# A change to a kernel

A Trainium2 kernel in Tile for eight cores. Each change is traced through the code before it is run; then its result is given, and at the end why.

## The inputs

From the reference program:

~~~python
kernel_name = 'mk_recurrent_d1_jaxref_r4_8e75fa'
~~~

The reference program's inputs, by name, type and shape, before any split over the cores:

~~~text
L0_attn_x: bfloat16 [8, 1024, 256]
L0_attn_Wq: bfloat16 [256, 256]
L0_attn_Wk: bfloat16 [256, 256]
L0_attn_Wv: bfloat16 [256, 256]
L0_attn_Wo: bfloat16 [256, 256]
L0_attn_rel_emb: bfloat16 [32, 16]
L0_ffn_router_weight: bfloat16 [8, 256]
L0_ffn_gate_up_proj: bfloat16 [8, 512, 256]
L0_ffn_down_proj: bfloat16 [8, 256, 256]
~~~

## The kernel

This version passes the check below. Lines that stand in the diff are not repeated here, as marked.

~~~python
import numpy as np
import ml_dtypes
from math import log
import concourse.bass as bass
from concourse import mybir
F32 = mybir.dt.float32
BF = mybir.dt.bfloat16
I32 = mybir.dt.int32
U32 = mybir.dt.uint32
ACT = mybir.ActivationFunctionType
ALU = mybir.AluOpType
AX = mybir.AxisListType
BFN = ml_dtypes.bfloat16
S, D, H, HD, E, F = 1024, 256, 16, 16, 8, 256
NT = S // 128
NSL = 23
RW = 258
MESH = ("core_a", "core_b", "hbm")
GROUP = [list(range(8))]
def input_shard_spec():
    return {
        "L0_attn_x": (MESH, None, None),
        "L0_ffn_gate_up_proj": (MESH, None, None),
        "L0_ffn_down_proj": (MESH, None, None),
    }
def _rope_table():
    inv = 1.0 / 10000.0 ** (np.arange(0, HD, 2, dtype=np.float32) / HD)
    fr = np.outer(np.arange(S, dtype=np.float32), inv)
    emb = np.concatenate([fr, fr], -1)
    blk = np.concatenate([np.cos(emb).T, np.sin(emb).T], 0)
    return np.tile(blk, (4, 1)).astype(np.float32)
def _buckets():
    rp = np.arange(256)
    large = 16 + (np.log(np.maximum(rp.astype(np.float32), 1.0) / np.float32(16)) / np.float32(log(8)) * np.float32(16)).astype(np.int32)
    return np.where(rp < 16, rp, np.minimum(large, 31))
def _bias_onehot():
    b = _buckets()
    o = np.zeros((33, 384), np.float32)
    for j in range(383):
        d = j - 127
        if d < 0:
            o[32, j] = 1.0
        else:
            o[b[d], j] += 1.0
            o[31, j] -= 1.0
    return o
def _dupsum():
    r = np.arange(128)
    return ((r[:, None] // 32 == r[None] // 32) & (r[:, None] % 16 == r[None] % 16)).astype(np.float32)
def _bf_consts():
    i = np.eye(128, dtype=np.float32)
    u = np.triu(np.ones((128, 128), np.float32), 1)
    return np.concatenate([i, i[::-1], _dupsum(), u, np.ones((128, 128), np.float32)], 1).astype(BFN)
def _row_ids():
    t = np.arange(NT)[None, :, None] * 128 + np.arange(128)[:, None, None]
    return (t + 1024 * np.arange(2)[None, None, :]).astype(np.int32)
def _small_consts():
    e = np.arange(8, dtype=np.float32)
    t = np.arange(24, dtype=np.float32)
    return np.tile(np.concatenate([e, t])[None], (128, 1)).astype(np.float32)
def kernel(tc, ins, outs):
    nc = tc.nc
    x = ins["L0_attn_x"]
    out = outs[0]
    c_bf = nc.inline_tensor(_bf_consts(), name="c_bf")
    c_rope = nc.inline_tensor(_rope_table(), name="c_rope")
    c_oh = nc.inline_tensor(_bias_onehot().astype(BFN), name="c_bias_onehot")
    c_rid = nc.inline_tensor(_row_ids().reshape(128, 16), name="c_rid")
    c_sm = nc.inline_tensor(_small_consts(), name="c_small")
# ... lines 70 to 82 stand in the diff
            return t if dt == F32 else t[:].bitcast(BF)
        xb = kp.tile([128, NT, D], BF, name="xb")
        xr = x[0].rearrange("(t p) d -> p t d", p=128)
        cbf = cp.tile([128, 640], BF, name="cbf")
        ident, flip, dup, utri, ones = (cbf[:, i * 128:(i + 1) * 128] for i in range(5))
        wraw = {}
        for nm in ("Wq", "Wk", "Wv", "Wo"):
            wraw[nm] = cp.tile([128, 2, D], BF, name="w_" + nm)
        def loadw(eng, nm):
            eng.dma_start(out=wraw[nm][:], in_=ins["L0_attn_" + nm][:, :].rearrange("(b p) n -> p b n", p=128))
        gu = cp.tile([128, 4, D], BF, name="gu")
        dn = cp.tile([128, 2, F], BF, name="dn")
        rw = cp.tile([E, D], BF, name="rw")
        rope = [cp.tile([128, 512], F32, name="rope%d" % n) for n in range(2)]
        oh = cp.tile([33, 384], BF, name="oh")
        rel = cp.tile([33, H], BF, name="rel")
        sm = cp.tile([128, 32], F32, name="sm")
        rid = cp.tile([128, 16], I32, name="rid")
# ... lines 101 to 141 stand in the diff
            rstd = tp.tile([128, 4], F32, name="rstd%d" % hf, bufs=1)
            for i in range(4):
                nc.vector.bn_stats(st[:, i, :], xb[:, 4 * hf + i, :])
# ... lines 145 to 277 stand in the diff
                for j in range(4):
# ... lines 279 to 391 stand in the diff
            cc.remote_dma_broadcast_einops(yall[:], ymine[:].rearrange("p t d -> p (t d)"), remote_sem=recv, repeat="R p f -> S p R f")
            cc.wait_inc(recv, 16, acquire=[yall[:]])
        nc.sync.dma_start(out=out[:, :, :].rearrange("r (t p) d -> p r t d", p=128), in_=yall[:].rearrange("p r (t d) -> p r t d", t=NT))
~~~

## The check

Each version is built for the chip and then run in the instruction-level simulator with its race detector on. The run must end, and the outputs must be finite and agree with the reference within bounds. A version can fail by a data race, a semaphore race, a deadlock, NaN or inf, wrong values, a read of memory that it has not written, or a refusal by the build. The simulator fills memory that was never written with NaN and refuses most reads of bytes that still belong to an earlier tile. Tile gives a tile its slot at its first write; tiles of one tag take their slots in the order in which the code first writes them, while other ready work may be reordered; a deadlock over slots is found when the kernel is built. The race detector takes semaphore waits and drains, with what follows from them, as order. Queue order serves between TensorE's matmuls and transposes, except in the row-tile case below; on another engine it does not order a compute instruction's write after an earlier compute instruction's read, whatever the distance. It also counts as data races, when nothing orders them, two engines on one PSUM bank and 32-partition quadrant, reads included; two matmuls from different row tiles of one tiling mode into one bank and quadrant; and two Pool instructions in which different Q7 cores both read or both write the same 16 partitions, the cores being counted from each operand's start partition. A wait on an engine's compute instruction covers its earlier compute instructions. Most reads of SBUF or PSUM bytes last written under another tensor's name are refused, padding included.

## Change 1, to the kernel above

~~~diff
--- before.py
+++ after.py
@@ -70,13 +70,15 @@
     eb_dram = nc.dram_tensor("eb_scratch", [16, 384], BF)
     xg_d = nc.dram_tensor("xg_scratch", [NSL * 128, RW], BF)
     y_d = nc.dram_tensor("y_scratch", [2 * S, D], BF)
+    PE, AC, DV, PO, SP = (mybir.EngineType.PE, mybir.EngineType.Activation, mybir.EngineType.DVE, mybir.EngineType.Pool, mybir.EngineType.SP)
     with (
         tc.sbuf_pool(name="const", bufs=1) as cp,
         tc.sbuf_pool(name="keep", bufs=1) as kp,
         tc.sbuf_pool(name="tmp", bufs=2) as tp,
         tc.psum_pool(name="psS", bufs=2) as pS,
-        tc.psum_pool(name="psA", bufs=2) as pA,
-        tc.psum_pool(name="psM", bufs=2) as pM,
+        tc.psum_pool(name="psA", bufs=1) as pA,
+        tc.psum_pool(name="psM", bufs=3) as pM,
+        tc.manual_schedule(engines={PE, AC, DV, PO, SP}),
     ):
         def misc(dt=F32):
             t = pM.tile([128, 512], F32, tag="m")
@@ -101,41 +103,55 @@
         fill = cp.tile([128, RW], BF, name="fill")
         xn = kp.tile([128, NT, 2, RW], BF, name="xn")
         KZ = [[kp.tile([128, 4, 512], BF, name="KZ%d%d" % (g, n)) for n in range(2)] for g in range(4)]
-        nc.vector.memset(rel[:], -30000.0)
-        nc.gpsimd.memset(fill[:], 2.0)
-        nc.sync.dma_start(out=xb[:, 0:4, :], in_=xr[:, 0:4, :])
-        nc.scalar.dma_start(out=cbf[:], in_=c_bf[:, :])
-        nc.scalar.dma_start(out=xb[:, 4:8, :], in_=xr[:, 4:8, :])
-        loadw(nc.sync, "Wq")
-        loadw(nc.scalar, "Wk")
-        nc.sync.dma_start(out=rw[:], in_=ins["L0_ffn_router_weight"][:, :])
-        nc.scalar.dma_start(out=rel[0:32, :], in_=ins["L0_attn_rel_emb"][:, :])
-        nc.sync.dma_start(out=rope[0][:], in_=c_rope[:, 0:512])
-        nc.scalar.dma_start(out=oh[:], in_=c_oh[:, :])
-        nc.scalar.dma_start(out=gu[:], in_=ins["L0_ffn_gate_up_proj"][0].rearrange("(b p) d -> p b d", p=128))
-        nc.sync.dma_start(out=dn[:], in_=ins["L0_ffn_down_proj"][0].rearrange("(b p) d -> p b d", p=128))
-        loadw(nc.scalar, "Wv")
-        nc.sync.dma_start(out=sm[:], in_=c_sm[:, :])
-        nc.scalar.dma_start(out=rid[:], in_=c_rid[:, :])
-        nc.sync.dma_start(out=rope[1][:], in_=c_rope[:, 512:1024])
-        nc.scalar.dma_start(out=xg_d[:, :].rearrange("(s p) d -> p s d", p=128), in_=fill[:].unsqueeze(1).to_broadcast([128, NSL, RW]))
-        loadw(nc.sync, "Wo")
-        for n in range(2):
-            for g in range(4):
-                nc.vector.memset(KZ[g][n][:], 0.0)
-        for t in range(NT):
-            nc.gpsimd.tensor_copy(xn[:, t, :, 256:258].bitcast(I32), rid[:, 2 * t:2 * t + 2].unsqueeze(2))
         xnT = [kp.tile([128, 2, 512], BF, name="xnT%d" % n) for n in range(2)]
+        xnR = [kp.tile([128, 2, 512], BF, name="xnR%d" % n) for n in range(2)]
         QT = [[kp.tile([128, 512], BF, name="QT%d%d" % (g, n)) for n in range(2)] for g in range(4)]
         VA = [kp.tile([128, H, 17], BF, name="VA%d" % t) for t in range(NT)]
         EB = [kp.tile([128, 4, 256], BF, name="EB%d" % g) for g in range(4)]
         wall = kp.tile([128, 8, 1536], BF, name="wall", tag="big")
+        wmine = kp.tile([128, 1536], BF, name="wmine")
         G = [kp.tile([128, D], F32, name="G%d" % t) for t in range(NT)]
         ctx = [kp.tile([128, 2, D], BF, name="ctx%d" % i) for i in range(4)]
         ymine = kp.tile([128, NT, D], BF, name="ymine")
-        mh = tp.tile([128, NT], F32, name="mh", bufs=1)
+        yy = kp.tile([128, 2, NT, D], BF, name="yy")
+        mh = kp.tile([128, NT], F32, name="mh")
+        nc.vector.memset(rel[:], -30000.0)
         nc.gpsimd.memset(mh[:], -0.5)
-        for hf in range(2):
+        nc.gpsimd.memset(fill[:], 2.0)
+        nc.sync.dma_start(out=xb[:, 0:4, :], in_=xr[:, 0:4, :])
+        nc.scalar.dma_start(out=cbf[:], in_=c_bf[:, :])
+        loadw(nc.sync, "Wq")
+        loadw(nc.scalar, "Wk")
+        nc.sync.dma_start(out=rel[0:32, :], in_=ins["L0_attn_rel_emb"][:, :])
+        nc.scalar.dma_start(out=oh[:], in_=c_oh[:, :])
+        nc.scalar.dma_start(out=xb[:, 4:8, :], in_=xr[:, 4:8, :])
+        nc.sync.dma_start(out=rope[0][:], in_=c_rope[:, 0:512])
+        loadw(nc.scalar, "Wv")
+        nc.sync.dma_start(out=rw[:], in_=ins["L0_ffn_router_weight"][:, :])
+        nc.sync.dma_start(out=gu[:], in_=ins["L0_ffn_gate_up_proj"][0].rearrange("(b p) d -> p b d", p=128))
+        nc.sync.dma_start(out=dn[:], in_=ins["L0_ffn_down_proj"][0].rearrange("(b p) d -> p b d", p=128))
+        nc.sync.dma_start(out=sm[:], in_=c_sm[:, :])
+        nc.sync.dma_start(out=rid[:], in_=c_rid[:, :])
+        nc.sync.dma_start(out=xg_d[:, :].rearrange("(s p) d -> p s d", p=128), in_=fill[:].unsqueeze(1).to_broadcast([128, NSL, RW]))
+        nc.vector.memset(KZ[0][0][:], 0.0)
+        nc.vector.memset(KZ[1][0][:], 0.0)
+        nc.gpsimd.memset(KZ[2][0][:].bitcast(F32), 0.0)
+        nc.gpsimd.memset(KZ[3][0][:].bitcast(F32), 0.0)
+        pb = misc()
+        nc.tensor.matmul(pb[0:16, 0:384], lhsT=rel[:], rhs=oh[:], start=True, stop=True)
+        eb0 = tp.tile([16, 384], BF, name="eb0", bufs=1)
+        nc.scalar.activation(eb0[:], pb[0:16, 0:384], ACT.Exp)
+        nc.scalar.dma_start(out=eb_dram[:, :], in_=eb0[:])
+        def padded(nm):
+            wp = cp.tile([128, 2, H, 4, 8], BF, name="p_" + nm)
+            wv = wraw[nm][:].rearrange("p b (h u e) -> p b h u e", h=H, u=2)
+            for b in range(2):
+                nc.gpsimd.tensor_copy(wp[:, b, :, 0:2, :], wv[:, b])
+                nc.gpsimd.tensor_scalar(wp[:, b, :, 2, :], wv[:, b, :, 1, :], -1.0, 0.0, ALU.mult, ALU.add)
+                nc.gpsimd.tensor_copy(wp[:, b, :, 3, :], wv[:, b, :, 0, :])
+            return wp[:].rearrange("p b h u e -> p b (h u e)")
+        lnt = {}
+        def ln_stats(hf):
             st = tp.tile([128, 4, 6], F32, name="st%d" % hf, bufs=1)
             mv = tp.tile([128, 4, 2], F32, name="mv%d" % hf, bufs=1)
             ve = tp.tile([128, 4], F32, name="ve%d" % hf, bufs=1)
@@ -145,133 +161,31 @@
                 nc.vector.bn_aggr(mv[:, i, :], st[:, i, :])
             nc.vector.tensor_scalar(ve[:], mv[:, :, 1], 1e-5, None, ALU.add)
             nc.gpsimd.tensor_tensor(rstd[:], ve[:], mh[:, 0:4], ALU.pow)
+            lnt[hf] = (mv, rstd)
+        def ln_apply(hf):
+            mv, rstd = lnt[hf]
             for i in range(4):
                 t = 4 * hf + i
                 nc.vector.tensor_scalar(xn[:, t, 0, 0:256], xb[:, t, :], mv[:, i, 0:1], rstd[:, i:i + 1], ALU.subtract, ALU.mult)
-                nc.scalar.copy(xn[:, t, 1, 0:256], xn[:, t, 0, 0:256])
             for db in range(2):
                 px = misc(BF)
                 for i in range(4):
                     nc.tensor.transpose(px[:, i * 128:(i + 1) * 128], xn[:, 4 * hf + i, 0, db * 128:(db + 1) * 128], ident)
                 nc.vector.tensor_copy(xnT[hf][:, db, :], px[:, 0:512])
-        prt = misc(BF)
-        rwT = tp.tile([128, 2, E], BF, name="rwT", bufs=1)
-        for b in range(2):
-            nc.tensor.transpose(prt[:, b * 8:b * 8 + 8], rw[:, b * 128:(b + 1) * 128], ident[0:8, 0:8])
-        nc.vector.tensor_copy(rwT[:], prt[:, 0:16].rearrange("p (b e) -> p b e", b=2))
-        plg = misc()
-        for t in range(NT):
-            for b in range(2):
-                nc.tensor.matmul(plg[:, t * 8:t * 8 + 8], lhsT=xnT[t // 4][:, b, (t % 4) * 128:(t % 4) * 128 + 128], rhs=rwT[:, b, :], start=b == 0, stop=b == 1)
-        r1 = lambda shape, dt, nm: tp.tile(shape, dt, name=nm, bufs=1)
-        lg = r1([128, NT, E], F32, "lg")
-        nc.vector.tensor_copy(lg[:], plg[:, 0:64].rearrange("p (t e) -> p t e", t=NT))
-        srt = r1([128, NT, 8], F32, "srt")
-        ix = r1([128, NT, 8], U32, "ix")
-        for t in range(NT):
-            nc.vector.max(srt[:, t, :], lg[:, t, :])
-            nc.vector.max_index(ix[:, t, :], srt[:, t, :], lg[:, t, :])
-        ixf = r1([128, NT, 2], F32, "ixf")
-        nc.vector.tensor_copy(ixf[:], ix[:, :, 0:2])
-        pick = r1([128, NT, 2, E], BF, "pick")
-        nc.vector.tensor_tensor(pick[:].rearrange("p t k e -> p (t k) e"), ixf[:].rearrange("p t k -> p (t k)").unsqueeze(2).to_broadcast([128, 16, 8]),
-                                sm[:, 0:8].unsqueeze(1).to_broadcast([128, 16, 8]), ALU.is_equal)
-        both = r1([128, NT, E], BF, "both")
-        nc.vector.tensor_tensor(both[:], pick[:, :, 0, :], pick[:, :, 1, :], ALU.add)
-        prk = misc()
-        rk = prk[:, 0:72].rearrange("p (t e) -> p t e", e=8)
-        nc.tensor.matmul(rk[:, 0:8, :], lhsT=utri, rhs=both[:], start=True, stop=False, skip_group_check=True)
-        for t in range(NT):
-            nc.tensor.matmul(rk[:, t + 1:9, :], lhsT=ones, rhs=both[:, t, :].unsqueeze(1).to_broadcast([128, 8 - t, E]), start=False, stop=t == NT - 1, skip_group_check=True)
-        ni = r1([128, E], I32, "ni")
-        nc.vector.tensor_scalar(ni[:], rk[:, 8, :], 127.0, None, ALU.add)
-        ns = r1([128, E], I32, "ns")
-        nc.vector.tensor_scalar(ns[:], ni[:], 7, None, ALU.logical_shift_right)
-        nf = r1([128, E], F32, "nf")
-        nc.vector.tensor_copy(nf[:], ns[:])
-        one8 = r1([128, E], F32, "one8")
-        nc.gpsimd.memset(one8[:], 1.0)
-        end = r1([128, E], F32, "end")
-        nc.vector.tensor_tensor_scan(end[:], one8[:], nf[:], 0.0, ALU.mult, ALU.add)
-        beg = r1([128, E], F32, "beg")
-        nc.vector.tensor_tensor(beg[:], end[:], nf[:], ALU.subtract)
-        nc.vector.tensor_scalar(beg[:], beg[:], 128.0, None, ALU.mult)
-        slot = r1([128, NT, E], F32, "slot")
-        nc.vector.tensor_tensor(slot[:], rk[:, 0:8, :], beg[:].unsqueeze(1).to_broadcast([128, NT, E]), ALU.add)
-        sel = r1([128, NT, 2, E], F32, "sel")
-        nc.vector.tensor_tensor(sel[:], pick[:], slot[:].unsqueeze(2).to_broadcast([128, NT, 2, E]), ALU.mult)
-        sid = r1([128, NT, 2], F32, "sid")
-        nc.vector.tensor_reduce(sid[:], sel[:], AX.X, ALU.add)
-        sidx = r1([128, 16], U32, "sidx")
-        nc.vector.tensor_copy(sidx[:], sid[:].rearrange("p t k -> p (t k)"))
-        scat = []
-        for t in range(NT):
-            for k in range(2):
-                i = nc.gpsimd.indirect_dma_start(
-                    out=xg_d[:, :], out_offset=bass.IndirectOffsetOnAxis(ap=sidx[:, 2 * t + k:2 * t + k + 1], axis=0),
-                    in_=xn[:, t, k, :], in_offset=None)
-                for p in scat:
-                    tc.declare_no_dep(i.ins, p.ins, reason="slots are distinct")
-                scat.append(i)
-        cmpt = r1([128, 24, E], F32, "cmpt")
-        nc.vector.tensor_tensor(cmpt[:], end[:].unsqueeze(1).to_broadcast([128, 24, E]), sm[:, 8:32].unsqueeze(2).to_broadcast([128, 24, E]), ALU.is_le)
-        etf = r1([128, 24], F32, "etf")
-        nc.vector.tensor_reduce(etf[:], cmpt[:], AX.X, ALU.add)
-        eti = r1([128, 24], I32, "eti")
-        nc.vector.tensor_scalar(eti[:], etf[:], 7.0, None, ALU.min)
-        dd = r1([128, NT], F32, "dd")
-        nc.vector.tensor_tensor(dd[:], srt[:, :, 1], srt[:, :, 0], ALU.subtract)
-        ee = r1([128, NT], F32, "ee")
-        nc.scalar.activation(ee[:], dd[:], ACT.Exp)
-        wden = r1([128, NT], F32, "wden")
-        nc.vector.tensor_scalar(wden[:], ee[:], 2.0, 2.0, ALU.mult, ALU.add)
-        w1 = kp.tile([128, NT], F32, name="w1")
-        nc.vector.reciprocal(w1[:], wden[:])
-        w2 = kp.tile([128, NT], F32, name="w2")
-        nc.vector.tensor_tensor(w2[:], w1[:], ee[:], ALU.mult)
-        wmine = kp.tile([128, 1536], BF, name="wmine")
-        for db in range(2):
-            pt = misc(BF)
-            for fb in range(4):
-                nc.tensor.transpose(pt[:, fb * 128:(fb + 1) * 128], gu[:, fb, db * 128:(db + 1) * 128], ident)
-            nc.scalar.copy(wmine[:, db * 512:(db + 1) * 512], pt[:, 0:512])
-        pt = misc(BF)
-        for fb in range(2):
-            for hb in range(2):
-                nc.tensor.transpose(pt[:, fb * 256 + hb * 128: fb * 256 + hb * 128 + 128], dn[:, hb, fb * 128:(fb + 1) * 128], ident)
-        nc.scalar.copy(wmine[:, 1024:1536], pt[:, 0:512])
-        with tc.collective(replica_groups=GROUP, shared_outs=[wall[:]], sems=1) as cc:
-            (recv,) = cc.sems
-            cc.remote_dma_broadcast_einops(wall[:], wmine[:], remote_sem=recv, repeat="R p f -> S p R f")
-            cc.wait_inc(recv, 16, acquire=[wall[:]])
-        pb = misc()
-        nc.tensor.matmul(pb[0:16, 0:384], lhsT=rel[:], rhs=oh[:], start=True, stop=True)
-        eb0 = tp.tile([16, 384], BF, name="eb0", bufs=1)
-        nc.scalar.activation(eb0[:], pb[0:16, 0:384], ACT.Exp)
-        nc.sync.dma_start(out=eb_dram[:, :], in_=eb0[:])
-        ebr = tp.tile([128, H, 256], BF, name="ebr", bufs=1)
-        nc.sync.dma_start(out=ebr[:], in_=bass.AP(eb_dram, 0, [[1, 128], [384, 16], [1, 256]]))
-        def padded(nm):
-            wp = cp.tile([128, 2, H, 4, 8], BF, name="p_" + nm)
-            wv = wraw[nm][:].rearrange("p b (h u e) -> p b h u e", h=H, u=2)
-            for b in range(2):
-                nc.gpsimd.tensor_copy(wp[:, b, :, 0:2, :], wv[:, b])
-                nc.gpsimd.tensor_scalar(wp[:, b, :, 2, :], wv[:, b, :, 1, :], -1.0, 0.0, ALU.mult, ALU.add)
-                nc.gpsimd.tensor_copy(wp[:, b, :, 3, :], wv[:, b, :, 0, :])
-            return wp[:].rearrange("p b h u e -> p b (h u e)")
-        wqp, wkp = padded("Wq"), padded("Wk")
-        for t in range(NT):
-            nc.gpsimd.memset(VA[t][:, :, 16:17], 1.0)
+            for db in range(2):
+                nc.gpsimd.tensor_copy(xnR[hf][:, db, :].rearrange("p (t q) -> p t q", t=4), rev(xnT[hf][:, db, :]))
+        def rev(ap):
+            return bass.AP(ap.tensor, ap.offset + 127, [list(ap.ap[0]), [128, 4], [-1, 128]])
         def qk(g, n):
             pq = misc()
             for b in range(2):
                 nc.tensor.matmul(pq[:], lhsT=wqp[:, b, g * 128:(g + 1) * 128], rhs=xnT[n][:, b, :], start=b == 0, stop=b == 1)
+            pk = misc()
+            for b in range(2):
+                nc.tensor.matmul(pk[:], lhsT=wkp[:, b, g * 128:(g + 1) * 128], rhs=rev(xnT[n][:, b, :]), start=b == 0, stop=b == 1)
+            ka = tp.tile([128, 512], BF, name="ka")
+            nc.vector.tensor_tensor(ka[:].rearrange("p (t q) -> p t q", t=4), pk[:].rearrange("p (t q) -> p t q", t=4), rev(rope[n][:]), ALU.mult)
             nc.vector.scalar_tensor_tensor(QT[g][n][:], pq[:], 0.25, rope[n][:], ALU.mult, ALU.mult)
-            pk = misc()
-            for b in range(2):
-                nc.tensor.matmul(pk[:], lhsT=wkp[:, b, g * 128:(g + 1) * 128], rhs=xnT[n][:, b, :], start=b == 0, stop=b == 1)
-            ka = tp.tile([128, 512], BF, name="ka")
-            nc.vector.tensor_tensor(ka[:], pk[:], rope[n][:], ALU.mult)
             pd = misc()
             nc.tensor.matmul(pd[:], lhsT=dup, rhs=ka[:], start=True, stop=True)
             if (g, n) == (0, 0):
@@ -279,113 +193,369 @@
                     (nc.scalar.copy if j < 2 else nc.vector.tensor_copy)(KZ[g][n][32 * j:32 * j + 32, j, :], pd[32 * j:32 * j + 32, :])
             else:
                 kd = tp.tile([128, 512], BF, name="kd")
-                nc.scalar.copy(kd[:], pd[:])
+                (nc.scalar.copy if n == 0 else nc.vector.tensor_copy)(kd[:], pd[:])
                 for j in range(4):
                     nc.sync.dma_start(out=KZ[g][n][32 * j:32 * j + 32, j, :], in_=kd[32 * j:32 * j + 32, :])
         def vproj(t):
             pv = misc()
             for b in range(2):
-                nc.tensor.matmul(pv[:, 0:256], lhsT=xnT[t // 4][:, b, (t % 4) * 128:(t % 4) * 128 + 128], rhs=wraw["Wv"][:, b, :], start=b == 0, stop=b == 1)
-            nc.scalar.copy(VA[t][:, :, 0:16], pv[:, 0:256].rearrange("p (h e) -> p h e", h=H))
-        for n in range(2):
-            for g in range(4):
-                qk(g, n)
-                vproj(4 * n + g)
-                if n == 0:
-                    for h in range(0, 4, 2):
-                        pe = misc()
-                        nc.tensor.matmul(pe[:], lhsT=flip, rhs=ebr[:, 4 * g + h:4 * g + h + 2, :].rearrange("p h c -> p (h c)"), start=True, stop=True)
-                        nc.vector.tensor_copy(EB[g][:, h:h + 2, :].rearrange("p h c -> p (h c)"), pe[:])
-        yscat = []
-        with tc.high_priority(offset=0):
-            for pr in range(12):
-                nn = min(2, NSL - 2 * pr)
-                xgs = tp.tile([128, 2, RW], BF, tag="xgs", bufs=3)
-                nc.sync.dma_start(out=xgs[:, 0:nn, :], in_=xg_d[256 * pr:256 * pr + 128 * nn, :].rearrange("(s p) d -> p s d", p=128))
-                pt = misc(BF)
-                for i in range(nn):
-                    for db in range(2):
-                        nc.tensor.transpose(pt[:, (2 * i + db) * 128:(2 * i + db) * 128 + 128], xgs[:, i, db * 128:(db + 1) * 128], ident)
-                xgT = tp.tile([128, 4, 128], BF, tag="xgT", bufs=2)
-                nc.vector.tensor_copy(xgT[:, 0:2 * nn, :], pt[:, 0:256 * nn].rearrange("p (i q) -> p i q", q=128))
-                py = misc()
-                ysb = tp.tile([128, 2, D], BF, tag="ysb", bufs=3)
-                for i in range(nn):
-                    ti = 2 * pr + i
-                    wst = tp.tile([128, 1536], BF, tag="wst", bufs=3)
-                    er = nc.sync.value_load(eti[0:1, ti:ti + 1], min_val=0, max_val=7)
-                    nc.sync.dma_start(out=wst[:], in_=wall[:, bass.ds(er, 1), :].rearrange("p o f -> p (o f)"))
-                    pg = misc()
-                    for fb in range(4):
-                        for b in range(2):
-                            nc.tensor.matmul(pg[:, fb * 128:(fb + 1) * 128], lhsT=wst[:, b * 512 + fb * 128: b * 512 + fb * 128 + 128], rhs=xgT[:, 2 * i + b, :], start=b == 0, stop=b == 1)
-                    th = tp.tile([128, 256], BF, tag="th", bufs=2)
-                    nc.scalar.activation(th[:], pg[:, 0:256], ACT.Tanh, scale=0.5)
-                    ga = tp.tile([128, 256], F32, tag="ga", bufs=2)
-                    nc.vector.scalar_tensor_tensor(ga[:], th[:], 1.0, pg[:, 0:256], ALU.add, ALU.mult)
-                    hT = tp.tile([128, 2, 128], BF, tag="hT", bufs=2)
-                    nc.vector.tensor_tensor(hT[:].rearrange("p b q -> p (b q)"), ga[:], pg[:, 256:512], ALU.mult)
-                    for fb in range(2):
-                        nc.tensor.matmul(py[:, 256 * i:256 * i + 256], lhsT=hT[:, fb, :], rhs=wst[:, 1024 + fb * 256:1024 + fb * 256 + 256], start=fb == 0, stop=fb == 1)
-                nc.vector.tensor_copy(ysb[:, 0:nn, :], py[:, 0:256 * nn].rearrange("p (i d) -> p i d", i=nn))
-                for i in range(nn):
-                    w = nc.gpsimd.indirect_dma_start(
-                        out=y_d[:, :], out_offset=bass.IndirectOffsetOnAxis(ap=xgs[:, i, 256:258].bitcast(U32), axis=0),
-                        in_=ysb[:, i, :], in_offset=None, bounds_check=2 * S - 1, oob_is_err=False)
-                    for p in yscat:
-                        tc.declare_no_dep(w.ins, p.ins, reason="rows are distinct")
-                    yscat.append(w)
-            yy = kp.tile([128, 2, NT, D], BF, name="yy")
-            for k in range(2):
-                nc.sync.dma_start(out=yy[:, k], in_=y_d[k * S:(k + 1) * S, :].rearrange("(t p) d -> p t d", p=128))
-            for t in range(NT):
-                z1 = tp.tile([128, D], F32, tag="z1")
-                nc.vector.tensor_scalar(z1[:], yy[:, 0, t, :], w1[:, t:t + 1], None, ALU.mult)
-                z = tp.tile([128, D], F32, tag="z")
-                nc.vector.scalar_tensor_tensor(z[:], yy[:, 1, t, :], w2[:, t:t + 1], z1[:], ALU.mult, ALU.add)
-                tz = tp.tile([128, D], F32, tag="tz")
-                nc.scalar.activation(tz[:], z[:], ACT.Tanh, scale=0.5)
-                nc.vector.scalar_tensor_tensor(G[t][:], tz[:], 1.0, z[:], ALU.add, ALU.mult)
-        for qb in range(4):
-            for g in range(4):
-                acc = pA.tile([128, 2, 4, 17], F32, tag="acc")
-                first = True
-                for kt in range(2 * qb + 2):
-                    q0 = max(kt * 128, qb * 256)
-                    w = qb * 256 + 256 - q0
-                    c0 = q0 - kt * 128
-                    s = pS.tile([128, 4, 256], F32, tag="s")
-                    qo = q0 % 512
-                    for j in range(4):
-                        nc.tensor.matmul(s[:, j, 0:w], lhsT=KZ[g][kt // 4][:, j, (kt % 4) * 128:(kt % 4) * 128 + 128], rhs=QT[g][qb // 2][:, qo:qo + w], start=True, stop=True)
-                    P = tp.tile([128, 4, 256], BF, tag="P", bufs=6)
-                    nc.scalar.activation(P[:, :, 0:w], s[:, :, 0:w], ACT.Exp)
-                    if c0 < 256:
-                        nw = min(256 - c0, w)
-                        nc.vector.tensor_tensor(P[:, :, 0:nw], P[:, :, 0:nw], EB[g][:, :, c0:c0 + nw], ALU.mult)
-                    for qt in range(2):
-                        qa = qb * 256 + qt * 128
-                        if qa < q0:
-                            continue
-                        for j in range(4):
-                            nc.tensor.matmul(acc[:, qt, j, :], lhsT=P[:, j, qa - q0: qa - q0 + 128], rhs=VA[kt][:, 4 * g + j, :], start=first, stop=(kt == qb * 2 + qt), skip_group_check=True)
-                            first = False
+                nc.tensor.matmul(pv[:, 0:256], lhsT=xnR[t // 4][:, b, (t % 4) * 128:(t % 4) * 128 + 128], rhs=wraw["Wv"][:, b, :], start=b == 0, stop=b == 1)
+            (nc.scalar.copy if t < 4 else nc.vector.tensor_copy)(VA[t][:, :, 0:16], pv[:, 0:256].rearrange("p (h e) -> p h e", h=H))
+        S_, A_ = {}, {}
+        units = [(qb, g, kt) for g in range(4) for qb in (0, 1) for kt in range(2 * qb + 2)]
+        units += [(qb, g, kt) for qb in (2, 3) for g in range(4) for kt in range(2 * qb + 2)]
+        def geo(u):
+            qb, g, kt = u
+            q0 = max(kt * 128, qb * 256)
+            return q0, qb * 256 + 256 - q0, q0 - kt * 128
+        def scores(i):
+            qb, g, kt = units[i]
+            q0, w, c0 = geo(units[i])
+            s = pS.tile([128, 4, 256], F32, tag="s")
+            qo = q0 % 512
+            for j in range(4):
+                nc.tensor.matmul(s[:, j, 0:w], lhsT=KZ[g][kt // 4][:, j, (kt % 4) * 128:(kt % 4) * 128 + 128], rhs=QT[g][qb // 2][:, qo:qo + w], start=True, stop=True)
+            S_[i] = s
+        def expo(i):
+            qb, g, kt = units[i]
+            q0, w, c0 = geo(units[i])
+            P = tp.tile([128, 4, 256], BF, tag="P", bufs=4)
+            s = S_[i]
+            nc.scalar.activation(P[:, :, 0:w], s[:, :, 0:w], ACT.Exp)
+            if c0 < 256:
+                nw = min(256 - c0, w)
+                nc.vector.tensor_tensor(P[:, :, 0:nw], P[:, :, 0:nw], EB[g][:, :, c0:c0 + nw], ALU.mult)
+            S_[i] = P
+        def values(i):
+            qb, g, kt = units[i]
+            q0, w, c0 = geo(units[i])
+            P = S_.pop(i)
+            if kt == 0:
+                A_[qb, g] = pA.tile([128, 2, 4, 17], F32, tag="acc", name="acc")
+            acc = A_[qb, g]
+            first = kt == 0
+            for qt in range(2):
+                qa = qb * 256 + qt * 128
+                if qa < q0:
+                    continue
+                for j in range(4):
+                    nc.tensor.matmul(acc[:, qt, j, :], lhsT=P[:, j, qa - q0: qa - q0 + 128], rhs=VA[kt][:, 4 * g + j, :], start=first, stop=(kt == qb * 2 + qt), skip_group_check=True)
+                    first = False
+            if kt == 2 * qb + 1:
                 rec = tp.tile([128, 2, 4], F32, tag="rec")
                 nc.vector.reciprocal(rec[:], acc[:, :, :, 16])
                 nc.vector.tensor_tensor(ctx[qb][:, :, 64 * g:64 * g + 64].rearrange("p t (j e) -> p t j e", j=4), acc[:, :, :, 0:16], rec[:].unsqueeze(3).to_broadcast([128, 2, 4, 16]), ALU.mult)
-            for qt in range(2):
-                t = qb * 2 + qt
-                pcb = misc(BF)
+        def final(t):
+            qb, qt = t // 2, t % 2
+            pcb = misc(BF)
+            for b in range(2):
+                nc.tensor.transpose(pcb[:, b * 128:(b + 1) * 128], ctx[qb][:, qt, b * 128:(b + 1) * 128], ident)
+            cT = tp.tile([128, 2, 128], BF, tag="cT")
+            nc.vector.tensor_copy(cT[:], pcb[:, 0:256].rearrange("p (b q) -> p b q", b=2))
+            yield
+            ps = misc()
+            for b in range(2):
+                nc.tensor.matmul(ps[:, 0:256], lhsT=cT[:, b, :], rhs=wraw["Wo"][:, b, :], start=b == 0, stop=b == 1)
+            sg = tp.tile([128, 256], F32, tag="sgf")
+            nc.vector.scalar_tensor_tensor(sg[:], ps[:, 0:256], 0.5, G[t][:], ALU.mult, ALU.mult)
+            nc.gpsimd.tensor_tensor(ymine[:, t, :], sg[:], xb[:, t, :], ALU.add)
+            yield
+        def wtrans():
+            for db in range(2):
+                pt = misc(BF)
+                for fb in range(4):
+                    nc.tensor.transpose(pt[:, fb * 128:(fb + 1) * 128], gu[:, fb, db * 128:(db + 1) * 128], ident)
+                nc.scalar.copy(wmine[:, db * 512:(db + 1) * 512], pt[:, 0:512])
+            pt = misc(BF)
+            for fb in range(2):
+                for hb in range(2):
+                    nc.tensor.transpose(pt[:, fb * 256 + hb * 128: fb * 256 + hb * 128 + 128], dn[:, hb, fb * 128:(fb + 1) * 128], ident)
+            nc.scalar.copy(wmine[:, 1024:1536], pt[:, 0:512])
+        r1 = lambda shape, dt, nm: tp.tile(shape, dt, name=nm, bufs=1)
+        sidx = r1([128, 16], U32, "sidx")
+        eti = r1([128, 24], I32, "eti")
+        w1 = kp.tile([128, NT], F32, name="w1")
+        w2 = kp.tile([128, NT], F32, name="w2")
+        sm_one = kp.tile([128, E], F32, name="sm_one")
+        nc.gpsimd.memset(sm_one[:], 1.0)
+        def router():
+            prt = misc(BF)
+            rwT = tp.tile([128, 2, E], BF, name="rwT", bufs=1)
+            for b in range(2):
+                nc.tensor.transpose(prt[:, b * 8:b * 8 + 8], rw[:, b * 128:(b + 1) * 128], ident[0:8, 0:8])
+            nc.vector.tensor_copy(rwT[:], prt[:, 0:16].rearrange("p (b e) -> p b e", b=2))
+            plg = misc()
+            for t in range(NT):
                 for b in range(2):
-                    nc.tensor.transpose(pcb[:, b * 128:(b + 1) * 128], ctx[qb][:, qt, b * 128:(b + 1) * 128], ident)
-                cT = tp.tile([128, 2, 128], BF, tag="cT")
-                nc.vector.tensor_copy(cT[:], pcb[:, 0:256].rearrange("p (b q) -> p b q", b=2))
-                ps = misc()
+                    nc.tensor.matmul(plg[:, t * 8:t * 8 + 8], lhsT=xnT[t // 4][:, b, (t % 4) * 128:(t % 4) * 128 + 128], rhs=rwT[:, b, :], start=b == 0, stop=b == 1)
+            lg = r1([128, NT, E], F32, "lg")
+            nc.vector.tensor_copy(lg[:], plg[:, 0:64].rearrange("p (t e) -> p t e", t=NT))
+            srt = r1([128, NT, 8], F32, "srt")
+            ix = r1([128, NT, 8], U32, "ix")
+            for t in range(NT):
+                nc.vector.max(srt[:, t, :], lg[:, t, :])
+                nc.vector.max_index(ix[:, t, :], srt[:, t, :], lg[:, t, :])
+            yield
+            ixf = r1([128, NT, 2], F32, "ixf")
+            nc.vector.tensor_copy(ixf[:], ix[:, :, 0:2])
+            pick = r1([128, NT, 2, E], BF, "pick")
+            nc.vector.tensor_tensor(pick[:].rearrange("p t k e -> p (t k) e"), ixf[:].rearrange("p t k -> p (t k)").unsqueeze(2).to_broadcast([128, 16, 8]),
+                                    sm[:, 0:8].unsqueeze(1).to_broadcast([128, 16, 8]), ALU.is_equal)
+            both = r1([128, NT, E], BF, "both")
+            nc.vector.tensor_tensor(both[:], pick[:, :, 0, :], pick[:, :, 1, :], ALU.add)
+            yield
+            prk = misc()
+            rk = prk[:, 0:72].rearrange("p (t e) -> p t e", e=8)
+            nc.tensor.matmul(rk[:, 0:8, :], lhsT=utri, rhs=both[:], start=True, stop=False, skip_group_check=True)
+            for t in range(NT):
+                nc.tensor.matmul(rk[:, t + 1:9, :], lhsT=ones, rhs=both[:, t, :].unsqueeze(1).to_broadcast([128, 8 - t, E]), start=False, stop=t == NT - 1, skip_group_check=True)
+            yield
+            ni = r1([128, E], I32, "ni")
+            nc.vector.tensor_scalar(ni[:], rk[:, 8, :], 127.0, None, ALU.add)
+            ns = r1([128, E], I32, "ns")
+            nc.vector.tensor_scalar(ns[:], ni[:], 7, None, ALU.logical_shift_right)
+            nf = r1([128, E], F32, "nf")
+            nc.vector.tensor_copy(nf[:], ns[:])
+            end = r1([128, E], F32, "end")
+            nc.vector.tensor_tensor_scan(end[:], sm_one[:], nf[:], 0.0, ALU.mult, ALU.add)
+            beg = r1([128, E], F32, "beg")
+            nc.vector.tensor_tensor(beg[:], end[:], nf[:], ALU.subtract)
+            nc.vector.tensor_scalar(beg[:], beg[:], 128.0, None, ALU.mult)
+            slot = r1([128, NT, E], F32, "slot")
+            nc.vector.tensor_tensor(slot[:], rk[:, 0:8, :], beg[:].unsqueeze(1).to_broadcast([128, NT, E]), ALU.add)
+            sel = r1([128, NT, 2, E], F32, "sel")
+            nc.vector.tensor_tensor(sel[:], pick[:], slot[:].unsqueeze(2).to_broadcast([128, NT, 2, E]), ALU.mult)
+            sid = r1([128, NT, 2], F32, "sid")
+            nc.vector.tensor_reduce(sid[:], sel[:], AX.X, ALU.add)
+            nc.vector.tensor_copy(sidx[:], sid[:].rearrange("p t k -> p (t k)"))
+            yield
+            cmpt = r1([128, 24, E], F32, "cmpt")
+            nc.vector.tensor_tensor(cmpt[:], end[:].unsqueeze(1).to_broadcast([128, 24, E]), sm[:, 8:32].unsqueeze(2).to_broadcast([128, 24, E]), ALU.is_le)
+            etf = r1([128, 24], F32, "etf")
+            nc.vector.tensor_reduce(etf[:], cmpt[:], AX.X, ALU.add)
+            nc.vector.tensor_scalar(eti[:], etf[:], 7.0, None, ALU.min)
+            dd = r1([128, NT], F32, "dd")
+            nc.vector.tensor_tensor(dd[:], srt[:, :, 1], srt[:, :, 0], ALU.subtract)
+            ee = r1([128, NT], F32, "ee")
+            nc.scalar.activation(ee[:], dd[:], ACT.Exp)
+            wden = r1([128, NT], F32, "wden")
+            nc.vector.tensor_scalar(wden[:], ee[:], 2.0, 2.0, ALU.mult, ALU.add)
+            nc.vector.reciprocal(w1[:], wden[:])
+            nc.vector.tensor_tensor(w2[:], w1[:], ee[:], ALU.mult)
+        def scatter():
+            scat = []
+            for t in range(NT):
+                for k in range(2):
+                    i = nc.gpsimd.indirect_dma_start(
+                        out=xg_d[:, :], out_offset=bass.IndirectOffsetOnAxis(ap=sidx[:, 2 * t + k:2 * t + k + 1], axis=0),
+                        in_=xn[:, t, k, :], in_offset=None)
+                    for p in scat:
+                        tc.declare_no_dep(i.ins, p.ins, reason="slots are distinct")
+                    scat.append(i)
+        xgs_, wst_, xgT_, pg_, hT_, py_ = {}, {}, {}, {}, {}, {}
+        def moe_load(ti):
+            if ti >= NSL:
+                return
+            if ti % 2 == 0:
+                nn = min(2, NSL - ti)
+                xgs = tp.tile([128, 2, RW], BF, tag="xgs", bufs=4)
+                nc.sync.dma_start(out=xgs[:, 0:nn, :], in_=xg_d[128 * ti:128 * ti + 128 * nn, :].rearrange("(s p) d -> p s d", p=128))
+                xgs_[ti // 2] = xgs
+            wst = tp.tile([128, 1536], BF, tag="wst", bufs=4)
+            er = nc.sync.value_load(eti[0:1, ti:ti + 1], min_val=0, max_val=7)
+            nc.sync.dma_start(out=wst[:], in_=wall[:, bass.ds(er, 1), :].rearrange("p o f -> p (o f)"))
+            wst_[ti] = wst
+        def moe_xt(ti):
+            if ti >= NSL:
+                return
+            pt = misc(BF)
+            for db in range(2):
+                nc.tensor.transpose(pt[:, db * 128:db * 128 + 128], xgs_[ti // 2][:, ti % 2, db * 128:(db + 1) * 128], ident)
+            xgT = tp.tile([128, 2, 128], BF, tag="xgT", bufs=2)
+            nc.vector.tensor_copy(xgT[:], pt[:, 0:256].rearrange("p (i q) -> p i q", q=128))
+            xgT_[ti] = xgT
+        def moe_gu(ti):
+            pg = misc()
+            wst, xgT = wst_[ti], xgT_.pop(ti)
+            for fb in range(4):
                 for b in range(2):
-                    nc.tensor.matmul(ps[:, 0:256], lhsT=cT[:, b, :], rhs=wraw["Wo"][:, b, :], start=b == 0, stop=b == 1)
-                sg = tp.tile([128, 256], F32, tag="sgf")
-                nc.vector.scalar_tensor_tensor(sg[:], ps[:, 0:256], 0.5, G[t][:], ALU.mult, ALU.mult)
-                nc.gpsimd.tensor_tensor(ymine[:, t, :], sg[:], xb[:, t, :], ALU.add)
+                    nc.tensor.matmul(pg[:, fb * 128:(fb + 1) * 128], lhsT=wst[:, b * 512 + fb * 128: b * 512 + fb * 128 + 128], rhs=xgT[:, b, :], start=b == 0, stop=b == 1)
+            th = tp.tile([128, 256], BF, tag="th", bufs=2)
+            nc.scalar.activation(th[:], pg[:, 0:256], ACT.Tanh, scale=0.5)
+            pg_[ti] = (pg, th)
+        def moe_act(ti):
+            pg, th = pg_.pop(ti)
+            ga = tp.tile([128, 256], F32, tag="ga", bufs=2)
+            nc.vector.scalar_tensor_tensor(ga[:], th[:], 1.0, pg[:, 0:256], ALU.add, ALU.mult)
+            hT = tp.tile([128, 2, 128], BF, tag="hT", bufs=2)
+            nc.vector.tensor_tensor(hT[:].rearrange("p b q -> p (b q)"), ga[:], pg[:, 256:512], ALU.mult)
+            hT_[ti] = hT
+        yscat = []
+        def moe_down(ti):
+            py = misc()
+            hT, wst = hT_.pop(ti), wst_.pop(ti)
+            for fb in range(2):
+                nc.tensor.matmul(py[:, 0:256], lhsT=hT[:, fb, :], rhs=wst[:, 1024 + fb * 256:1024 + fb * 256 + 256], start=fb == 0, stop=fb == 1)
+            py_[ti] = py
+        def moe_out(ti):
+            ysb = tp.tile([128, D], BF, tag="ysb", bufs=4)
+            nc.vector.tensor_copy(ysb[:], py_.pop(ti)[:, 0:256])
+            w = nc.gpsimd.indirect_dma_start(
+                out=y_d[:, :], out_offset=bass.IndirectOffsetOnAxis(ap=xgs_[ti // 2][:, ti % 2, 256:258].bitcast(U32), axis=0),
+                in_=ysb[:], in_offset=None, bounds_check=2 * S - 1, oob_is_err=False)
+            for p in yscat:
+                tc.declare_no_dep(w.ins, p.ins, reason="rows are distinct")
+            yscat.append(w)
+        def moe():
+            for k in range(2):
+                moe_load(k)
+            moe_xt(0)
+            yield
+            for s_ in range(NSL + 2):
+                moe_load(s_ + 2)
+                if s_ >= 1 and s_ - 1 < NSL:
+                    moe_act(s_ - 1)
+                if s_ < NSL:
+                    moe_gu(s_)
+                yield
+                if s_ >= 1 and s_ - 1 < NSL:
+                    moe_down(s_ - 1)
+                moe_xt(s_ + 1)
+                yield
+                if s_ >= 1 and s_ - 1 < NSL:
+                    moe_out(s_ - 1)
+            for k in range(2):
+                nc.sync.dma_start(out=yy[:, k], in_=y_d[k * S:(k + 1) * S, :].rearrange("(t p) d -> p t d", p=128))
+        z_ = {}
+        def mix(t):
+            z1 = tp.tile([128, D], F32, tag="z1")
+            nc.vector.tensor_scalar(z1[:], yy[:, 0, t, :], w1[:, t:t + 1], None, ALU.mult)
+            z = tp.tile([128, D], F32, tag="z")
+            nc.vector.scalar_tensor_tensor(z[:], yy[:, 1, t, :], w2[:, t:t + 1], z1[:], ALU.mult, ALU.add)
+            tz = tp.tile([128, D], F32, tag="tz")
+            nc.scalar.activation(tz[:], z[:], ACT.Tanh, scale=0.5)
+            z_[t] = (z, tz)
+        def mix2(t):
+            z, tz = z_.pop(t)
+            nc.vector.scalar_tensor_tensor(G[t][:], tz[:], 1.0, z[:], ALU.add, ALU.mult)
+        wqp = padded("Wq")
+        ln_stats(0)
+        wkp = padded("Wk")
+        for g in range(4):
+            nc.sync.dma_start(out=EB[g][:], in_=bass.AP(eb_dram, 384 * 4 * g, [[1, 128], [384, 4], [1, 256]]))
+        nc.sync.dma_start(out=rope[1][:], in_=c_rope[:, 512:1024])
+        loadw(nc.sync, "Wo")
+        for t in range(NT):
+            nc.gpsimd.memset(VA[t][:, :, 16:17], 1.0)
+        ln_apply(0)
+        qk(0, 0)
+        vproj(0)
+        vproj(1)
+        ln_stats(1)
+        def early():
+            vproj(2)
+            vproj(3)
+            yield
+            qk(1, 0)
+            yield
+            ln_apply(1)
+            yield
+            rt = router()
+            next(rt)
+            for t in range(NT):
+                nc.gpsimd.tensor_copy(xn[:, t, 1, 0:256], xn[:, t, 0, 0:256])
+                nc.gpsimd.tensor_copy(xn[:, t, :, 256:258].bitcast(I32), rid[:, 2 * t:2 * t + 2].unsqueeze(2))
+            for g in range(4):
+                nc.gpsimd.memset(KZ[g][1][:].bitcast(F32), 0.0)
+            yield
+            next(rt)
+            yield
+            next(rt)
+            yield
+            next(rt)
+            yield
+            for _ in rt:
+                pass
+            yield
+            qk(2, 0)
+            yield
+            wtrans()
+            yield
+            with tc.collective(replica_groups=GROUP, shared_outs=[wall[:]], sems=1) as cc:
+                (recv,) = cc.sems
+                cc.remote_dma_broadcast_einops(wall[:], wmine[:], remote_sem=recv, repeat="R p f -> S p R f")
+                scatter()
+                cc.wait_inc(recv, 16, acquire=[wall[:]])
+            yield
+            qk(3, 0)
+            yield
+            for g in range(4):
+                qk(g, 1)
+                yield
+                vproj(4 + g)
+                yield
+        scores(0)
+        N = len(units)
+        EARLY_AT = {i: 1 for i in range(24)}
+        moeg = moe()
+        MOE0 = 30
+        mixes = iter([(f, t) for t in range(NT) for f in (mix, mix2)])
+        fins = None
+        done = False
+        def pull(gen):
+            try:
+                next(gen)
+                return True
+            except StopIteration:
+                return False
+        eg = early()
+        mixed = 0
+        tails = [final(t) for t in range(6)]
+        for i in range(N):
+            if i + 1 < N:
+                scores(i + 1)
+            expo(i)
+            for _ in range(EARLY_AT.get(i, 0)):
+                pull(eg)
+            if i == 23:
+                while pull(eg):
+                    pass
+            if i >= MOE0:
+                if not done:
+                    for _ in range(2 if i % 3 else 1):
+                        if not done:
+                            done = not pull(moeg)
+                            if done:
+                                mixed = i + 4
+                elif i >= mixed:
+                    k = i - mixed
+                    if k < NT:
+                        mix(k)
+                    if 1 <= k <= NT:
+                        mix2(k - 1)
+                    if k > NT and tails:
+                        if not pull(tails[0]):
+                            tails.pop(0)
+                            if tails:
+                                pull(tails[0])
+            if i >= 1:
+                values(i - 1)
+        print("mixed at unit", mixed, "tails left", len(tails))
+        values(N - 1)
+        if not done:
+            while pull(moeg):
+                pass
+            mixed = N
+        for k in range(N - mixed, NT + 1):
+            if k < NT:
+                mix(k)
+            if k >= 1:
+                mix2(k - 1)
+        tails += [final(6), final(7)]
+        while tails:
+            for q in list(tails):
+                if not pull(q):
+                    tails.remove(q)
         yall = kp.tile([128, 8, NT * D], BF, name="yall", tag="big")
         with tc.collective(replica_groups=GROUP, shared_outs=[yall[:]], sems=1) as cc:
             (recv,) = cc.sems
~~~

### Trace

1. Hunks in order.
   - Hunk 1: `psA` goes to 1 buffer and `psM` to 3. `tc.manual_schedule` is added over five engines.
   - Hunk 2: DMA loads are reordered and KZ clears split. `xnR` is added, `padded` moved, and `ebr` and the flip matmuls removed. Layer norm is split into `ln_stats` and `ln_apply`.
   - Hunk 3: `rev` feeds K and rope, and V reads `xnR`. Router, scatter and collective are moved.
   - Hunk 4: attention becomes 80 `units` with `scores`/`expo`/`values`. `early`, `moe`, `mix` and `final` are interleaved, several as generators. Among the tags touched are `m`, `s`, `acc`, `P`, `cT`, `wst`, `xgs`, `hT`, `xgT`, `ysb`.

2. PSUM space. `s` is [128,4,256] F32 = 4096 B = 2 banks, times 2 = 4 banks. `acc` is 2·4·17·4 = 544 B, so 1 bank. `m` is 512·4 = 2048 B, 3 banks. The sum is 8, and the Trainium skill's PSUM page gives 8 banks of 2 KiB per partition. It fits exactly.

3. Is the reversal consistent? `rev` starts at offset +127 with dims [128,4],[-1,128], so each 128-key block runs backwards. K's moving operand and its rope factor both use it, so KZ columns are reversed. `vproj` takes `xnR`, copied from `rev(xnT)`, so VA rows are reversed too. EB is now read as [[1,128],[384,4],[1,256]] without flip; formerly flip mapped row p to 127−p. The highest index in a head is 127+255 = 382 < 384. Values agree, and the router still reads unreversed `xnT`. `rev` is defined below `ln_apply`, but the first call comes later.

4. Are the early pieces written before use? `units` has 6 per g for qb 0,1, so 24, then 4·6 + 4·8 = 56, hence N = 80. Pull 1 (i=0) gives VA2 and VA3; the first need is unit 4's values at i=5. Pull 2 (i=1) is `qk(1,0)`; unit 6 is scored at i=5. Pull 9 (i=8) is `qk(2,0)`; unit 12 is scored at i=11. Pull 12 (i=11) is `qk(3,0)`; unit 18 is scored at i=17. The eight pulls for n=1 end at pull 20 (i=19), and unit 24 is scored at i=23. KZ[g][1] is cleared in pull 4, before any `qk(g,1)`. All writes precede their reads.

5. Can `s`, `acc` or `P` lock? At trip i, `scores(i+1)` takes the slot released by `expo(i-1)`, one trip back. A new `acc` is first written after the previous group's reciprocal and multiply have been issued. `P` holds at most i and i−1 of its 4 buffers. These release from earlier code.

6. MoE steady state, say s_=10. `moe_load(12)` makes wst 9, 10, 11 and 12 live, exactly 4; wst 8 was last read by `moe_down(8)` in trip 9. On tag `m`: pg 10, then py 9, then pt 11 are three live at most. `moe_out(9)` and `moe_act(10)` read py 9 and pg 10 before pg 11 is written. No other `m` user runs meanwhile, since `early` is drained at i=23 and MoE starts at 30.

7. Is putting `scatter()` between the broadcast and `cc.wait_inc` sound? Its sources `sidx`, `xn` and `rid` are produced in pulls 4–7 at the latest, before pull 11. How the collective context treats foreign DMAs is not shown, so nothing rests on it.

8. When does the MoE generator end? It has 1 + 2·25 = 51 yields, so pull 52 stops. Trips give 1 pull when i%3==0, else 2, that is 5 per three trips from i=30. After i=59 the count is 50, after i=60 it is 51, and at i=61 pull 52 ends it. So `mixed = 65`, and at i=79 k = 14.

9. Mixes occupy k=0..8. Tail pulls happen at k=9..14:
   - k=9: t0 first half; k=10: t0 second half.
   - k=11: t0 stops and is popped, t1 first half; k=12: t1 second half.
   - k=13: t1 popped, t2 first half; k=14: t2 second half.
   
   Four tails are left: t2 (only its end), t3, t4, t5. `range(80-65, 9)` is empty. Then `tails += [final(6), final(7)]`.

10. The last loop runs `for q in list(tails): if not pull(q)`, one pull for each tail per round. Round one: t2 ends, then the first halves of t3, t4, t5, t6 and t7 are issued, before any second half. Each first half writes a `misc(BF)` tile and a `cT`; each `cT` is read only by the second half's `lhsT=cT[:, b, :]`. Can five `cT` be open? `cT = tp.tile([128, 2, 128], BF, tag="cT")` has no `bufs`, so the pool's 2 hold.

11. Following the slots. cT of t3 and t4 take both buffers (t1's and t2's are released by their issued matmuls). cT of t5 needs t3's buffer, released by t3's `ps` matmuls in round two. On tag `m`, with slots named A, B, C: pcb t3 = A, t4 = B, t5 = C. t3's and t4's copies finish, so pcb t6 = A, t7 = B. Next in tag order is t3's `ps`, which needs one of the slots held by pcb t5, t6, t7. Each frees only when its copy into `cT` runs, and those copies wait for a `cT` buffer. That buffer waits for t3's `ps`. The cycle is closed.

12. Could reordering break it? Tiles of one tag are first written in code order: t3's `ps` follows pcb t7 on `m`, and the `cT` of t5 precedes those of t6 and t7. Moving other ready work frees no slot of either tag. Manual scheduling only fixes order further. With one `m` slot more, t3's `ps` could start; with 3 it cannot.

13. Remaining places. Growth is small: `xnR` adds 4 KiB, `wst` 3 KiB and `xgs` about 1 KiB, while `ebr` drops 8 KiB and `P` drops 4 KiB. The `big` tag still passes from `wall` to `yall` after the MoE loads.

14. Weighing: the lock in the final round-robin follows from fixed counts (5 first halves, 2 `cT`, 3 `m`) and no schedule avoids it; slot cycles are met at build, ahead of any run fault. The open point of step 7 ranks below. The forecast is a deadlock over slots in the tail of `final`.

Verdict before the run: it deadlocks (chance of passing: 5 in 100).

### Result

The version deadlocked.

~~~text
concourse.bass_interp.DeadlockException: Deadlock detected!
Tile cT_2920 (needed by I-2921, InstTensorCopy from kernel.py::254) is waiting for a slot of tag 'cT' (without tag= or offset=, a tile's tag is its name) of pool 'tmp' (bufs=2); all of that tag's slots are held by cT_2910, cT_2915.
Tile t_2932 (needed by I-2933, InstMatmult from kernel.py::258) is waiting for a slot of tag 'm' of pool 'psM' (bufs=3); all of that tag's slots are held by t_2917, t_2922, t_2927.
If the tiles on a line above must be live at the same time, raise bufs= for their tag or give some of them another tag.
Core 0, ins I-2926, InstTensorCopy from kernel.py::254 deadlocked waiting for instruction I-2921, InstTensorCopy from kernel.py::254 to start in instruction I-2926
Core 0, ins I-2931, InstTensorCopy from kernel.py::254 deadlocked waiting for instruction I-2926, InstTensorCopy from kernel.py::254 to start in instruction I-2931
Core 0, ins I-2934, InstMatmult from kernel.py::258 deadlocked waiting for instruction I-2933, InstMatmult from kernel.py::258 to start in instruction I-2934
Core 0, ins I-2936, InstTensorScalarPtr from kernel.py::260 deadlocked waiting for instruction I-2934, InstMatmult from kernel.py::258 to complete in instruction I-2936
Core 0, ins I-2936, InstTensorScalarPtr from kernel.py::260 deadlocked waiting for instruction I-2931, InstTensorCopy from kernel.py::254 to start in instruction I-2936
Core 0, ins I-2937, InstTensorTensor from kernel.py::261 deadlocked waiting for instruction I-2936, InstTensorScalarPtr from kernel.py::260 to complete in instruction I-2937
Core 0, ins I-2939, InstMatmult from kernel.py::258 deadlocked waiting for instruction I-2933, InstMatmult from kernel.py::258 to start in instruction I-2939
Core 0, ins I-2940, InstMatmult from kernel.py::258 deadlocked waiting for ins
~~~

## Trying a fix

Steps 10 and 11 found it. Slots cT_2910 and cT_2915 belong to t3 and t4; cT_2920 is t5's, wanted by I-2921. The three `m` holders, t_2917, t_2922 and t_2927, are the pcb tiles of t5, t6 and t7; t_2932 is t3's `ps`, wanted by I-2933. The message is cut at its end. The last loop must stop opening further tails before a second half has been issued.

~~~diff
--- before.py
+++ after.py
@@ -554,5 +554,5 @@
         tails += [final(6), final(7)]
         while tails:
-            for q in list(tails):
+            for q in tails[:2]:
                 if not pull(q):
                     tails.remove(q)
~~~

Round one ends t2 and issues the first half of t3. Round two issues t3's second half before t4's first, and later rounds repeat this, so two `cT` buffers and three `m` slots always suffice. The slice is a copy, so removing from `tails` is safe, and every tail is still drained. PSUM stays at 8 banks. The remaining risk is a fault that the build deadlock hid, such as a race around `scatter()` inside the collective or in the reversed reads; neither looks likely. Chance of passing: 83 in 100.

The patched version passed the check.

The pass confirms that the closing loop held the only fault this check finds; the patched version was not run on a chip. The patch cures the cycle but adds more order than needed. Each tail's second half now precedes the next tail's first half, so the closing loop's interleaving of tails is given up, though two `cT` buffers would allow two open tails. The unit loop needs no mending: it already pulls its tails one after another.

## Why change 1 failed

The rule is that tiles of one tag are first written in code order and only `bufs` of them can be live; it comes from the stated check, and the message shows it at work. Before the change, both halves for one t stood together in one loop body, so each `cT` had its reader issued before the next `cT` was written.

On a chip. The build stops while the instructions are being ordered, so no program exists and nothing reaches a chip.

The trace in hindsight. The forecast was right. Steps 8 to 12 decided it: pull 52 at i=61, `mixed` 65, four tails left, five first halves against two `cT` and three `m`.

Step 1 misfiles under hunk 2 "`ebr` and the flip matmuls removed" and the layer norm split: `ebr` goes and `ln_apply` appears in the third hunk, and the flip matmul goes in the fourth. It also puts "V reads `xnR`" under hunk 3, while the `vproj` line that reads `xnR` changes in the fourth. Nothing rests on this.

Step 7 left open `scatter()` inside the collective. The patched version keeps it and passes the check; moreover `cc.wait_inc` by default executes nothing and holds no engine.

To carry over. When a loop body is split into generators pulled round-robin, count how many first halves are issued before the first second half, and compare that with `bufs` of every tag held across the yield. A surplus alone need not lock: it does when the first halves left waiting hold every slot of the tag that the second half needs next. Here five less two `cT` leaves three waiting, and they hold all three `m` slots.
